# A change to a kernel

A Trainium2 kernel in raw Bass. Each change is traced through the code before it is run; then its result is given, and at the end why.

## The inputs

The reference program's inputs, by name, type and shape:

~~~text
L0_attn_x: float32 [2, 4096, 512]
L0_attn_A: float32 [128]
L0_attn_Wb: float32 [512, 128]
L0_attn_bb: float32 [128]
L0_attn_Wc: float32 [128, 512]
L0_attn_bc: float32 [512]
L0_attn_Wd: float32 [512, 512]
L0_attn_bd: float32 [512]
L0_attn_Wdelta: float32 [512, 128]
L0_attn_bdelta: float32 [128]
L0_ffn_W_r: float32 [512, 512]
L0_ffn_W_k: float32 [512, 512]
L0_ffn_W_v: float32 [512, 512]
L0_ffn_mu_r: float32 [512]
L0_ffn_mu_k: float32 [512]
~~~

## The kernel

This version passes the check below. Parts that the changes do not touch are left out, as marked.

~~~python
from contextlib import ExitStack
import concourse.bass as bass
from concourse import mybir
ALU = mybir.AluOpType
ACT = mybir.ActivationFunctionType
F32 = mybir.dt.float32
F32R = mybir.dt.float32r
P = 128
TILE = 512
TB = TILE // P
EPS = 1e-5
CLIP = 20.0
SOFTPLUS_MAX = 30.0
def state_space_mixer_and_channel_mixer(nc, x_in, vectors, bc, bd, w_delta, w_b, w_c, w_d, w_r, w_k, w_v, out):
    NB, T, DM = x_in.shape
    DH = w_c.shape[0]
    CH = DM // P
    NT = NB * T // TILE
    assert NB == 2 and DH == P and DM == 512 and NT % 2 == 0
    x_d = x_in.rearrange("b (n p) d -> p (b n) d", p=P)
    out_d = out.rearrange("b (n p) d -> p (b n) d", p=P)
    with ExitStack() as ctx:
        def sb(name, shape, dt=F32):
            return ctx.enter_context(nc.sbuf_tensor(name, shape, dt))
        def bank(name):
            return ctx.enter_context(nc.psum_tensor(name, [P, 512], F32))
        def sem(name):
            return ctx.enter_context(nc.semaphore(name))
        wdelta_hi, wdelta_lo = sb("wdelta_hi", [P, CH, DH], F32R), sb("wdelta_lo", [P, CH, DH], F32R)
        wb_hi, wb_lo = sb("wb_hi", [P, CH, DH], F32R), sb("wb_lo", [P, CH, DH], F32R)
        wc_hi, wc_lo = sb("wc_hi", [P, DM], F32R), sb("wc_lo", [P, DM], F32R)
        wd_hi, wd_lo = sb("wd_hi", [P, CH, DM], F32R), sb("wd_lo", [P, CH, DM], F32R)
        wr_hi, wr_lo = sb("wr_hi", [P, CH, DM], F32R), sb("wr_lo", [P, CH, DM], F32R)
        wk_hi, wk_lo = sb("wk_hi", [P, CH, DM], F32R), sb("wk_lo", [P, CH, DM], F32R)
        wv_hi, wv_lo = sb("wv_hi", [P, CH, DM], F32R), sb("wv_lo", [P, CH, DM], F32R)
        bias_rows = sb("bias_rows", [P, DM], F32R)
        ones = sb("ones", [P, P], F32R)
        ident = sb("ident", [P, P])
        vecs = sb("vecs", [P, vectors.shape[1]])
        x = sb("x", [P, 2, TB, DM])
        x1 = sb("x1", [P, 2, TB, DM])
        xn = sb("xn", [P, TB, DM])
        xT_hi, xT_lo = sb("xT_hi", [P, CH, TILE], F32R), sb("xT_lo", [P, CH, TILE], F32R)
        x1n = sb("x1n", [P, TB, DM])
        x1T = sb("x1T", [P, CH, TILE + 1])
        mix_hi, mix_lo = sb("mix_hi", [P, CH, TILE], F32R), sb("mix_lo", [P, CH, TILE], F32R)
        ka_hi, ka_lo = sb("ka_hi", [P, CH, TILE], F32R), sb("ka_lo", [P, CH, TILE], F32R)
        sig = sb("sig", [P, TB, DM])
        relu = sb("relu", [P, 2, TILE])
        mixf = sb("mixf", [P, CH, TILE])
# ... lines 51 to 54 left out
        h_hi, h_lo = sb("h_hi", [P, TILE], F32R), sb("h_lo", [P, TILE], F32R)
        smalls = sb("smalls", [P, 4 * 2 * 6 + 4 * TB * 5 + 3 * TB + 2 * CH + 2 + 2 * NB + NB * CH])
# ... lines 57 to 76 left out
        kr_bank = [bank("kr0"), bank("kr1")]
        z_bank, b_bank = bank("zb"), bank("bb")
        av_bank = [bank("av0"), bank("av1"), z_bank, b_bank]
        tr_bank = [bank("tr0"), bank("tr1")]
        s_vec, s_w = sem("vectors_loaded"), [sem(f"weight{i}_loaded") for i in range(9)]
        s_stored = [sem("stored_even"), sem("stored_odd")]
        s_ident, s_const, s_asoft = sem("ident_ready"), sem("constants_ready"), sem("a_softplus")
        s_wsplit, s_whi, s_bias = sem("weights_split"), sem("weight_hi"), sem("bias_rows")
        s_krv_hi, s_krv_split = sem("krv_weight_hi"), sem("krv_weights_split")
        nmp = [sem(f"ln{i + 1}_mean_rstd") for i in range(4)]
        s_x0 = [sem(f"x_tile0_block{tb}_loaded") for tb in range(TB)]
        s_xl = [sem("x_loaded_even"), sem("x_loaded_odd")]
# ... lines 89 to 92 left out
        delta_done, a_done, cum_done, cumc_done = sem("delta_done"), sem("a_done"), sem("cum_done"), sem("cum_carried")
        c_done, dc_done, g_done, bbar_done = sem("clip_done"), sem("step_done"), sem("decay_done"), sem("bbar_done")
        col0_done, h_done, hhi_done, h_split = sem("cum_col0"), sem("h_done"), sem("h_hi_done"), sem("h_split")
        relu_done, kahi_done, sq_done, ka_split = sem("relu_done"), sem("ka_hi_done"), sem("square_done"), sem("ka_split")
        bn1, mv1, bn2, mv2 = sem("bn1"), sem("mv1"), sem("bn2"), sem("mv2")
        bn3, mv3, bn4, mv4 = sem("bn3"), sem("mv3"), sem("bn4"), sem("mv4")
# ... lines 99 to 101 left out
        xn_done, xhi_done, xlo_done = sem("xn_done"), sem("xT_hi_done"), sem("xT_lo_done")
        u2_done, x1_done, x1n_done, evac_done = sem("u2_done"), sem("x1_done"), sem("x1n_done"), sem("x1T_done")
        x1c_done = sem("x1T_col0")
        prev_done, mixf_done, mixhi_done, mix_split = sem("prev_scaled"), sem("mixf_done"), sem("mix_hi_done"), sem("mix_split")
        sig_done, w_done, u4_done, y_done = sem("sig_done"), sem("w_done"), sem("u4_done"), sem("y_done")
        block = ctx.enter_context(nc.Block())
        def run(eng, first, step, last):
            first()
            step(1, 1, 0, True)
            with eng.Fori(1, NT // 2 - 1) as i:
                step(2 * i, 0, i, True)
                step(2 * i + 1, 1, i, True)
            step(NT - 2, 0, NT // 2 - 1, eng is not nc.sync)
            step(NT - 1, 1, NT // 2 - 1, False)
            last()
        WEIGHTS = [(w_delta, x1n[:, 0, :]), (w_b, x1n[:, 1, :]), (w_d, x1[:, 0, :, :]), (w_c, x1n[:, 2, :]),
                   (bc, x1n[:, 3, :]), (bd, relu[:, 0, :]), (w_k, x1[:, 1, :, :]), (w_r, sig[:, :, :]), (w_v, mixf[:, :, :])]
        STAGED = [s for _, s in WEIGHTS]
        SPLITS = [0, 1, 2, 3]
        KRV = [(wk_hi, wk_lo), (wr_hi, wr_lo), (wv_hi, wv_lo)]
        CONSTANTS = 10
        V_ORDER = [2, 3, 0, 1]
        @block.sync
        def _(sp):
            def load_x(par, block):
                sp.dma_start(x[:, par, :, :], x_d[:, bass.ds(block + par * T // P, TB), :]).then_inc(s_xl[par], 16)
            def load_weight(n):
                src, dst = WEIGHTS[n]
                sp.dma_start(dst, src).then_inc(s_w[n], 16)
            for tb in range(TB):
                sp.dma_start(x[:, 0, tb, :], x_d[:, tb, :]).then_inc(s_x0[tb], 16)
            sp.dma_start(vecs[:, :], vectors).then_inc(s_vec, 16)
            for n in range(6):
                load_weight(n)
            load_x(1, 0)
            for n in range(6, 9):
                load_weight(n)
            def step(t, par, j, more):
                if more:
                    sp.wait_ge(x1_done, 4 * t + 4)
                    load_x(par, (j + 1) * TB)
                sp.wait_ge(y_done, 4 * t)
                sp.dma_start(out_d[:, bass.ds((j + par - 1) * TB + (1 - par) * T // P, TB), :],
                             x1[:, 1 - par, :, :]).then_inc(s_stored[1 - par], 16)
            def first():
                sp.wait_ge(x1_done, 4)
                load_x(0, TB)
            run(sp, first, step, lambda: None)
            for n, tb in enumerate(V_ORDER):
                sp.wait_ge(y_done, 4 * NT - 3 + n)
                sp.dma_start(out_d[:, NT * TB - TB + tb, :], x1[:, 1, tb, :]).then_inc(s_stored[1], 16)
            sp.wait_ge(s_stored[0], 16 * NT // 2)
            sp.wait_ge(s_stored[1], 16 * (NT // 2 - 1 + TB))
        @block.tensor
        def _(pe):
            def three(dst, pairs, first=True, last=True):
                for n, (a_hi, a_lo, b_hi, b_lo) in enumerate(pairs):
                    pe.matmul(dst, a_hi, b_hi, start=first and n == 0, stop=False)
                    pe.matmul(dst, a_hi, b_lo, start=False, stop=False)
                    mm = pe.matmul(dst, a_lo, b_hi, start=False, stop=last and n == len(pairs) - 1)
                return mm
            def cols(w, c, m):
                return w[:, c, m * P:(m + 1) * P]
            def proj(t, z_free, b_free):
                pe.wait_ge(xlo_done, 4 * t + 4)
                if z_free is not None:
                    pe.wait_ge(*z_free)
                three(z_bank[:, :], [(wdelta_hi[:, c, :], wdelta_lo[:, c, :], xT_hi[:, c, :], xT_lo[:, c, :])
                                     for c in range(CH)]).then_inc(z_ready, 1)
                if b_free is not None:
                    pe.wait_ge(*b_free)
                three(b_bank[:, :], [(wb_hi[:, c, :], wb_lo[:, c, :], xT_hi[:, c, :], xT_lo[:, c, :])
                                     for c in range(CH)]).then_inc(b_ready, 1)
            def att_x(t, tb):
                if tb == 0 and (not isinstance(t, int) or t >= 2):
                    pe.wait_ge(w_done, 4 * t - 4)
                pe.matmul(av_bank[tb][:, :], ones[:, :], bias_rows[:, :], start=True, stop=False)
                three(av_bank[tb][:, :], [(cols(xT_hi, c, tb), cols(xT_lo, c, tb), wd_hi[:, c, :], wd_lo[:, c, :])
                                          for c in range(CH)], first=False, last=False)
            def att_h(t, tb):
                if tb == 0:
                    pe.wait_ge(h_split, t + 1)
                hs = slice(tb * P, (tb + 1) * P)
                three(av_bank[tb][:, :], [(h_hi[:, hs], h_lo[:, hs], wc_hi[:, :], wc_lo[:, :])],
                      first=False).then_inc(att_ready, 1)
            def att(t, t1_next):
                for tb in range(TB):
                    att_x(t, tb)
                    att_h(t, tb)
                    if t1_next:
                        t1(t + 1, tb)
            def t1(t, tb, after_t2=True):
                pe.wait_ge(xn_done, 4 * t + tb + 1)
                if tb >= 2:
                    pe.wait_ge(xlo_done, 4 * t + tb - 1)
                elif after_t2:
                    pe.wait_ge(evac_done, 4 * (t - 2) + 3 + tb)
                for c in range(CH):
                    mm = pe.transpose(tr_bank[tb % 2][:, c * P:(c + 1) * P], xn[:, tb, c * P:(c + 1) * P], ident[:, :])
                mm.then_inc(t1_ready, 1)
            def t2(t, tb, after_t1):
                pe.wait_ge(x1n_done, 4 * t + tb + 1)
                if tb >= 2:
                    pe.wait_ge(evac_done, 4 * t + tb - 1)
                elif after_t1:
                    pe.wait_ge(xlo_done, 4 * t + 7 + tb)
                else:
                    pe.wait_ge(evac_done, 4 * t - 1 + tb)
                for c in range(CH):
                    mm = pe.transpose(tr_bank[tb % 2][:, c * P:(c + 1) * P], x1n[:, tb, c * P:(c + 1) * P], ident[:, :])
                mm.then_inc(t2_ready, 1)
            def k_product(u):
                pe.wait_ge(mix_split, 8 * u + 4)
                pe.wait_ge(sig_done, 4 * u)
                for f in range(CH):
                    if f >= 2:
                        pe.wait_ge(relu_done, 4 * u + f - 1)
                    three(kr_bank[f % 2][:, :], [(cols(wk_hi, c, f), cols(wk_lo, c, f), mix_hi[:, c, :], mix_lo[:, c, :])
                                                 for c in range(CH)]).then_inc(k_ready, 1)
            def r_product(u, tb):
                if tb == 0:
                    pe.wait_ge(mix_split, 8 * u + 8)
                if tb < 2:
                    pe.wait_ge(relu_done, 4 * u + 3 + tb)
                else:
                    pe.wait_ge(sig_done, 4 * u + tb - 1)
                three(kr_bank[tb % 2][:, :], [(cols(mix_hi, c, tb), cols(mix_lo, c, tb), wr_hi[:, c, :], wr_lo[:, c, :])
                                              for c in range(CH)]).then_inc(r_ready, 1)
            def v_product(u, tb, after_att=True):
                if tb == V_ORDER[0]:
                    pe.wait_ge(ka_split, 4 * u + 4)
                    if after_att:
                        pe.wait_ge(u2_done, 4 * u + 8)
                    else:
                        pe.wait_ge(w_done, 4 * u)
                three(av_bank[tb][:, :], [(cols(ka_hi, f, tb), cols(ka_lo, f, tb), wv_hi[:, f, :], wv_lo[:, f, :])
                                              for f in range(CH)]).then_inc(v_ready, 1)
            def first():
                pe.wait_ge(s_ident, 2)
                for tb in range(TB):
                    t1(0, tb, after_t2=False)
                pe.wait_ge(s_wsplit, 2)
                proj(0, None, None)
                pe.wait_ge(s_wsplit, 4)
                pe.wait_ge(s_const, CONSTANTS)
                att_x(0, 0)
                att_x(0, 1)
                pe.wait_ge(s_wsplit, 5)
                att_h(0, 0)
                att_h(0, 1)
                att_x(0, 2)
                att_h(0, 2)
                t1(1, 0, after_t2=False)
                t1(1, 1, after_t2=False)
                att_x(0, 3)
                att_h(0, 3)
                t1(1, 2)
                t1(1, 3)
                proj(1, (u2_done, 3), (u2_done, 4))
                t2(0, 0, after_t1=True)
                t2(0, 1, after_t1=True)
                att_x(1, 0)
                t2(0, 2, after_t1=True)
                t2(0, 3, after_t1=True)
                att_x(1, 1)
            def step(t, par, j, more):
                u = t - 1
                if isinstance(t, int) and t == 1:
                    pe.wait_ge(s_krv_split, 1)
                    k_product(u)
                    att_h(t, 0)
                    t1(t + 1, 0)
                    att_h(t, 1)
                    t1(t + 1, 1)
                    for tb in (2, 3):
                        att_x(t, tb)
                        att_h(t, tb)
                        t1(t + 1, tb)
                    pe.wait_ge(s_krv_split, 3)
                else:
                    proj(t, (w_done, 4 * t - 7), (w_done, 4 * t - 6))
                    k_product(u)
                    att(t, t1_next=more)
                r_product(u, 0)
                r_product(u, 1)
                t2(t, 0, more)
                t2(t, 1, more)
                r_product(u, 2)
                r_product(u, 3)
                t2(t, 2, more)
                t2(t, 3, more)
                for tb in V_ORDER:
                    v_product(u, tb)
            def last():
                u = NT - 1
                k_product(u)
                for tb in range(TB):
                    r_product(u, tb)
                for tb in V_ORDER:
                    v_product(u, tb, after_att=False)
            run(pe, first, step, last)
        @block.scalar
        def _(act):
# ... lines 305 to 310 left out
            def decay(t):
                act.wait_ge(dc_done, t + 1)
                nc.scalar.activation(soft[:, :], soft[:, :], ACT.Exp).then_inc(g_done, 1)
            def k_square(u, f):
                if f == 0:
                    act.wait_ge(ka_split, 4 * u)
                if f >= 2:
                    act.wait_ge(ka_split, 4 * u + f - 1)
                act.wait_ge(k_ready, 4 * u + f + 1)
                nc.scalar.activation(relu[:, f % 2, :], kr_bank[f % 2][:, :], ACT.Relu).then_inc(relu_done, 1)
                act.wait_ge(relu_done, 4 * u + f + 1)
                nc.scalar.activation(ka_hi[:, f, :], relu[:, f % 2, :], ACT.Square).then_inc(kahi_done, 1)
            def normalise(out_ap, in_ap, kind, tb):
                return nc.scalar.activation(out_ap, in_ap, ACT.Identity, bias=nmr[:, kind, tb:tb + 1],
                                            scale=rstd[:, kind, tb:tb + 1])
            def xn_block(t, tb):
                if isinstance(t, int) and t < 2:
                    if tb % 2 == 0:
                        act.wait_ge(nm[0], 2 * t + tb // 2 + 1)
                elif tb == 0:
                    act.wait_ge(nm[0], t + 3)
                normalise(xn[:, tb, :], x[:, t_parity[0], tb, :], 0, tb).then_inc(xn_done, 1)
            def xT_hi_block(t, tb):
                act.wait_ge(t1_ready, 4 * t + tb + 1)
                nc.scalar.copy(xT_hi[:, :, tb * P:(tb + 1) * P],
                               tr_bank[tb % 2][:, :].rearrange("p (c k) -> p c k", c=CH)).then_inc(xhi_done, 1)
            def u2_block(t, par, j, tb):
                if tb == 0:
                    act.wait_ge(s_stored[par], 16 * j)
                if tb % 2 == 0:
                    act.wait_ge(nm[1], 2 * t + tb // 2 + 1)
                normalise(x1[:, par, tb, :], av_bank[tb][:, :], 1, tb).then_inc(u2_done, 1)
            def sigmoid(u, tb):
                if tb == 0:
                    act.wait_ge(y_done, 4 * u)
                act.wait_ge(r_ready, 4 * u + tb + 1)
                nc.scalar.activation(sig[:, tb, :], kr_bank[tb % 2][:, :], ACT.Sigmoid).then_inc(sig_done, 1)
            def x1T_block(t, par, tb):
                psum = tr_bank[tb % 2][:, :].rearrange("p (c k) -> p c k", c=CH)
                if tb == 0:
                    act.wait_ge(mixf_done, 8 * t)
                    nc.scalar.copy(x1T[:, :, 0], x1T_carry[:, par, :]).then_inc(x1c_done, 1)
                act.wait_ge(t2_ready, 4 * t + tb + 1)
                if tb == TB - 1:
                    nc.scalar.copy(x1T_carry[:, par, :], psum[:, :, P - 1]).then_inc(x1c_done, 1)
                nc.scalar.copy(x1T[:, :, 1 + tb * P:1 + (tb + 1) * P], psum).then_inc(evac_done, 1)
            def scale_prev(u, for_r, c):
                if not for_r and c == 0:
                    act.wait_ge(evac_done, 4 * u + 4)
                    act.wait_ge(mix_split, 8 * u)
                elif for_r:
                    act.wait_ge(mix_split, 8 * u + c + 1)
                nc.scalar.mul(mixf[:, c, :], x1T[:, c, 0:TILE],
                              (nmu_r if for_r else nmu_k)[:, c:c + 1]).then_inc(prev_done, 1)
            def u4_block(u, tb):
                if isinstance(u, int) and u == NT - 1:
                    act.wait_ge(nm[3], 2 * u + V_ORDER.index(tb) + 1)
                elif tb % 2 == 0:
                    act.wait_ge(nm[3], 2 * u + V_ORDER.index(tb) // 2 + 1)
                normalise(sig[:, tb, :], sig[:, tb, :], 3, tb).then_inc(u4_done, 1)
            def weight_hi(n):
                act.wait_ge(s_w[6 + n], 16)
                nc.scalar.copy(KRV[n][0][:, :, :], STAGED[6 + n]).then_inc(s_krv_hi, 1)
            t_parity = [0]
            def first():
                act.preload_act_table_set("natural_log_exp_and_others")
                for tb in range(TB):
                    xn_block(0, tb)
                for tb in range(TB):
                    xT_hi_block(0, tb)
                act.wait_ge(s_asoft, 1)
                nc.scalar.activation(a_tmp[:, 0:1], a_tmp[:, 0:1], ACT.Exp).then_inc(s_asoft, 1)
                act.wait_ge(s_asoft, 2)
                nc.scalar.activation(a_tmp[:, 0:1], a_tmp[:, 0:1], ACT.Ln, bias=1.0).then_inc(s_asoft, 1)
                weight_hi(0)
                softplus_exp_log(0)
                weight_hi(1)
                decay(0)
                t_parity[0] = 1
                for tb in range(TB):
                    xn_block(1, tb)
                weight_hi(2)
                xT_hi_block(1, 0)
                xT_hi_block(1, 1)
                u2_block(0, 0, 0, 0)
                u2_block(0, 0, 0, 1)
                xT_hi_block(1, 2)
                xT_hi_block(1, 3)
                u2_block(0, 0, 0, 2)
                u2_block(0, 0, 0, 3)
                for tb in range(TB):
                    x1T_block(0, 0, tb)
                act.wait_ge(s_krv_split, 3)
                act.wait_ge(s_const, CONSTANTS)
                for c in range(CH):
                    scale_prev(0, 0, c)
            def step(t, par, j, more):
                u = t - 1
                t_parity[0] = 1 - par
                softplus_exp_log(t)
                if not isinstance(t, int) or t >= 2:
                    u4_block(t - 2, 0)
                    u4_block(t - 2, 1)
                k_square(u, 0)
                scale_prev(u, 1, 0)
                scale_prev(u, 1, 1)
                k_square(u, 1)
                decay(t)
                scale_prev(u, 1, 2)
                scale_prev(u, 1, 3)
                k_square(u, 2)
                if more:
                    xn_block(t + 1, 0)
                    xn_block(t + 1, 1)
                k_square(u, 3)
                if more:
                    xn_block(t + 1, 2)
                    xn_block(t + 1, 3)
                if more:
                    for tb in range(3):
                        xT_hi_block(t + 1, tb)
                u2_block(t, par, j, 0)
                u2_block(t, par, j, 1)
                if more:
                    xT_hi_block(t + 1, 3)
                sigmoid(u, 0)
                u2_block(t, par, j, 2)
                u2_block(t, par, j, 3)
                sigmoid(u, 1)
                x1T_block(t, par, 0)
                x1T_block(t, par, 1)
                sigmoid(u, 2)
                sigmoid(u, 3)
                x1T_block(t, par, 2)
                x1T_block(t, par, 3)
                for c in range(CH):
                    scale_prev(t, 0, c)
                u4_block(u, 2)
                u4_block(u, 3)
            def last():
                u = NT - 1
                u4_block(u - 1, 0)
                u4_block(u - 1, 1)
                for f in range(CH):
                    k_square(u, f)
                    scale_prev(u, 1, f)
                for tb in range(TB):
                    sigmoid(u, tb)
                for tb in V_ORDER:
                    u4_block(u, tb)
            run(act, first, step, last)
        @block.vector
        def _(dve):
            v = nc.vector
            def norm_stats(kind, tb, in_ap, bn, done, n):
                v.bn_stats(stats[:, kind, tb % 2, :], in_ap).then_inc(bn, 1)
                dve.drain()
                v.bn_aggr(mv[:, kind, tb, :], stats[:, kind, tb % 2, :]).then_inc(done, 1)
            def ln1_block(t, par, tb):
                norm_stats(0, tb, x[:, par, tb, :], bn1, mv1, 4 * t + tb)
            def ln1_stats(t, par, j):
                dve.wait_ge(s_xl[par], 16 * (j + par))
                for tb in range(TB):
                    ln1_block(t, par, tb)
            def xT_lo_block(t, tb):
                dve.wait_ge(xhi_done, 4 * t + tb + 1)
                ks = slice(tb * P, (tb + 1) * P)
                v.tensor_tensor(xT_lo[:, :, ks], tr_bank[tb % 2][:, :].rearrange("p (c k) -> p c k", c=CH),
                                xT_hi[:, :, ks].bitcast(F32), ALU.subtract).then_inc(xlo_done, 1)
            def softplus_clamp(t):
                dve.wait_ge(z_ready, t + 1)
                v.tensor_scalar(soft[:, :], z_bank[:, :], bdelta_v, SOFTPLUS_MAX, ALU.add, ALU.min).then_inc(zc_done, 1)
            def log_decay(t, par):
                dve.wait_ge(l_done, t + 1)
# ... lines 485 to 509 left out
            def k_lo(u, f):
                dve.wait_ge(kahi_done, 4 * u + f + 1)
                v.tensor_tensor(relu[:, f % 2, :], relu[:, f % 2, :], relu[:, f % 2, :], ALU.mult).then_inc(sq_done, 1)
                dve.wait_ge(sq_done, 4 * u + f + 1)
                v.tensor_tensor(ka_lo[:, f, :], relu[:, f % 2, :], ka_hi[:, f, :].bitcast(F32), ALU.subtract).then_inc(ka_split, 1)
            def mix(u, for_r, c):
                mu = (mu_r if for_r else mu_k)[:, c:c + 1]
                dve.wait_ge(prev_done, 8 * u + 4 * for_r + c + 1)
                v.scalar_tensor_tensor(mixf[:, c, :], x1T[:, c, 1:], mu, mixf[:, c, :], ALU.mult, ALU.add).then_inc(mixf_done, 1)
            def mix_split_chunk(u, for_r, c):
                n = 8 * u + 4 * for_r + c
                dve.wait_ge(mixf_done, n + 1)
                if c == 0:
                    dve.wait_ge(k_ready if for_r else r_ready, 4 * u + 4 * for_r)
                v.tensor_copy(mix_hi[:, c, :], mixf[:, c, :]).then_inc(mixhi_done, 1)
                dve.wait_ge(mixhi_done, n + 1)
                v.tensor_tensor(mix_lo[:, c, :], mixf[:, c, :], mix_hi[:, c, :].bitcast(F32), ALU.subtract).then_inc(mix_split, 1)
            def ln2_stats(t, tb):
                dve.wait_ge(att_ready, 4 * t + tb + 1)
                norm_stats(1, tb, av_bank[tb][:, :], bn2, mv2, 4 * t + tb)
            def ln3_stats(t, par, tb):
                dve.wait_ge(x1_done, 4 * t + tb + 1)
                norm_stats(2, tb, x1[:, par, tb, :], bn3, mv3, 4 * t + tb)
            def x1n_block(t, par, tb):
                if tb == 0:
                    dve.wait_ge(t2_ready, 4 * t)
                if tb % 2 == 0:
                    dve.wait_ge(rs[2], 2 * t + tb // 2 + 1)
                v.tensor_scalar(x1n[:, tb, :], x1[:, par, tb, :], mv[:, 2, tb, 0:1], rstd[:, 2, tb:tb + 1],
                                ALU.subtract, ALU.mult).then_inc(x1n_done, 1)
            def gate(u, n):
                tb = V_ORDER[n]
                if n == 0:
                    dve.wait_ge(sig_done, 4 * u + 4)
                dve.wait_ge(v_ready, 4 * u + n + 1)
                v.tensor_tensor(sig[:, tb, :], av_bank[tb][:, :], sig[:, tb, :], ALU.mult).then_inc(w_done, 1)
                dve.wait_ge(w_done, 4 * u + n + 1)
                norm_stats(3, tb, sig[:, tb, :], bn4, mv4, 4 * u + n)
            def y_add_last(n):
                tb = V_ORDER[n]
                dve.wait_ge(u4_done, 4 * NT - 3 + n)
                v.tensor_tensor(x1[:, 1, tb, :], x1[:, 1, tb, :], sig[:, tb, :], ALU.add).then_inc(y_done, 1)
            def split(n, hi, lo):
                stage = STAGED[n]
                dve.wait_ge(s_w[n], 16)
                v.tensor_copy(hi, stage).then_inc(s_whi, 1)
                dve.wait_ge(s_whi, SPLITS.index(n) + 1)
                v.tensor_tensor(lo, stage, hi.bitcast(F32), ALU.subtract).then_inc(s_wsplit, 1)
            def first():
# ... lines 559 to 599 left out
                    ln1_block(1, 1, tb)
                ln2_stats(0, 0)
                ln2_stats(0, 1)
                xT_lo_block(1, 0)
                xT_lo_block(1, 1)
                ln2_stats(0, 2)
                ln3_stats(0, 0, 0)
                ln3_stats(0, 0, 1)
                xT_lo_block(1, 2)
                ln2_stats(0, 3)
                xT_lo_block(1, 3)
                x1n_block(0, 0, 0)
                x1n_block(0, 0, 1)
                ln3_stats(0, 0, 2)
# ... lines 614 to 616 left out
                x1n_block(0, 0, 3)
                for c in range(CH):
                    mix(0, 0, c)
                    mix_split_chunk(0, 0, c)
            def step(t, par, j, more):
                u = t - 1
                if not isinstance(t, int) or t > 1:
                    softplus_clamp(t)
                if more:
                    ln1_stats(t + 1, 1 - par, j + par)
                log_decay(t, par)
                k_lo(u, 0)
                recurrence(t, par)
                k_lo(u, 1)
                mix(u, 1, 0)
                mix(u, 1, 1)
                k_lo(u, 2)
                mix(u, 1, 2)
                mix(u, 1, 3)
                k_lo(u, 3)
                mix_split_chunk(u, 1, 0)
                ln2_stats(t, 0)
                if more:
                    xT_lo_block(t + 1, 0)
                mix_split_chunk(u, 1, 1)
                ln2_stats(t, 1)
                mix_split_chunk(u, 1, 2)
                if more:
                    xT_lo_block(t + 1, 1)
                mix_split_chunk(u, 1, 3)
                ln2_stats(t, 2)
                if more:
                    xT_lo_block(t + 1, 2)
                ln3_stats(t, par, 0)
                ln2_stats(t, 3)
                ln3_stats(t, par, 1)
                if more:
                    xT_lo_block(t + 1, 3)
                x1n_block(t, par, 0)
                x1n_block(t, par, 1)
                ln3_stats(t, par, 2)
                ln3_stats(t, par, 3)
                x1n_block(t, par, 2)
                x1n_block(t, par, 3)
                if more:
                    for c in range(CH):
                        mix(t, 0, c)
                        mix_split_chunk(t, 0, c)
                        gate(u, c)
                else:
                    for c in range(CH):
                        mix(t, 0, c)
                        mix_split_chunk(t, 0, c)
                    for n in range(TB):
                        gate(u, n)
            def last():
                u = NT - 1
                for f in range(CH):
                    k_lo(u, f)
                    mix(u, 1, f)
                for c in range(CH):
                    mix_split_chunk(u, 1, c)
                for n in range(TB):
                    gate(u, n)
                    if n:
                        y_add_last(n - 1)
                y_add_last(TB - 1)
            run(dve, first, step, last)
        @block.gpsimd
        def _(pool):
            g = nc.gpsimd
            def scales(kind, tb, blocks, ready, n_ready, n):
                s = slice(tb, tb + blocks)
                pool.wait_ge(ready, n_ready)
                g.tensor_tensor(vare[:, kind, s], mv[:, kind, s, 1], epsilon[:, 0:blocks], ALU.add).then_inc(ve[kind], 1)
                pool.wait_ge(ve[kind], n + 1)
                g.tensor_tensor(rstd[:, kind, s], vare[:, kind, s], mhalf[:, 0:blocks], ALU.pow).then_inc(rs[kind], 1)
                if kind == 2:
                    return
                pool.wait_ge(rs[kind], n + 1)
                g.tensor_tensor(nmr[:, kind, s], mv[:, kind, s, 0], rstd[:, kind, s], ALU.mult).then_inc(nmp[kind], 1)
                pool.wait_ge(nmp[kind], n + 1)
                g.tensor_tensor(nmr[:, kind, s], nmr[:, kind, s], minus1[:, 0:blocks], ALU.mult).then_inc(nm[kind], 1)
            def ln1_pairs(t):
                for pair in range(2):
                    scales(0, 2 * pair, 2, mv1, 4 * t + 2 * pair + 2, 2 * t + pair)
            def weight_lo(n):
                pool.wait_ge(s_krv_hi, n + 1)
                g.tensor_tensor(KRV[n][1][:, :, :], STAGED[6 + n], KRV[n][0][:, :, :].bitcast(F32),
                                ALU.subtract).then_inc(s_krv_split, 1)
            def x1_scales(t, pair):
                scales(1, 2 * pair, 2, mv2, 4 * t + 2 * pair + 2, 2 * t + pair)
            def x1_add(t, par, tb):
                pool.wait_ge(u2_done, 4 * t + tb + 1)
                g.tensor_tensor(x1[:, par, tb, :], x1[:, par, tb, :], x[:, par, tb, :], ALU.add).then_inc(x1_done, 1)
            def x1n_scales(t, pair):
                scales(2, 2 * pair, 2, mv3, 4 * t + 2 * pair + 2, 2 * t + pair)
            def y_scales(u, pair):
                scales(3, V_ORDER[2 * pair], 2, mv4, 4 * u + 2 * pair + 2, 2 * u + pair)
            def y_add(u, par, n):
                tb = V_ORDER[n]
                pool.wait_ge(u4_done, 4 * u + n + 1)
                g.tensor_tensor(x1[:, par, tb, :], x1[:, par, tb, :], sig[:, tb, :], ALU.add).then_inc(y_done, 1)
            def x1_tile(t, par):
                x1_scales(t, 0)
                x1_add(t, par, 0)
                x1_add(t, par, 1)
                x1_scales(t, 1)
                x1n_scales(t, 0)
                x1_add(t, par, 2)
                x1_add(t, par, 3)
                x1n_scales(t, 1)
            def y_tile(u, par):
                for pair in range(2):
                    y_scales(u, pair)
                    y_add(u, par, 2 * pair)
                    y_add(u, par, 2 * pair + 1)
            def first():
                g.memset(ident[:, :], 0.0).then_inc(s_ident, 1)
                pool.wait_ge(s_ident, 1)
                g.affine_select(out=ident[:, :], in_=ident[:, :], compare_op=ALU.not_equal, fill=1.0, base=0,
                                pattern=[[-1, P]], channel_multiplier=1).then_inc(s_ident, 1)
                pool.wait_ge(s_const, 8)
                ln1_pairs(0)
                weight_lo(0)
                weight_lo(1)
                ln1_pairs(1)
                weight_lo(2)
                x1_tile(0, 0)
            def step(t, par, j, more):
                if more:
                    scales(0, 0, TB, mv1, 4 * t + 8, t + 3)
                x1_tile(t, par)
                y_tile(t - 1, 1 - par)
            def last():
                for n in range(TB):
                    scales(3, V_ORDER[n], 1, mv4, 4 * (NT - 1) + n + 1, 2 * (NT - 1) + n)
            run(pool, first, step, last)
def kernel(**inputs):
# ... lines 756 to 761 left out
    def chunked(w):
        return w.reshape(w.shape[0] // 128, 128, w.shape[1]).transpose(1, 0, 2)
    def rows(b):
        return _np.broadcast_to(b[None, :], (128, b.shape[0]))
# ... lines 766 to 775 left out
    args = {k: nc.dram_tensor(f"in_{k}_dram", v.shape, _mybir.dt.from_np(v.dtype), kind="ExternalInput").ap()
            for k, v in arrays.items()}
    out = nc.dram_tensor("out_dram", a["x"].shape, _mybir.dt.float32, kind="ExternalOutput").ap()
# ... lines 779 to 783 left out
~~~

## The check

Each version is built for the chip and then run in the instruction-level simulator with its race detector on. The run must end, and the outputs must be finite and agree with the reference within bounds. A version can fail by a data race, a semaphore race, a deadlock, NaN or inf, wrong values, a read of memory that it has not written, or a refusal by the build. The simulator fills memory that was never written with NaN and refuses most reads of bytes that still belong to an earlier tile.

## Change 1, to the kernel above

~~~diff
--- before.py
+++ after.py
@@ -82,7 +82,7 @@
         s_stored = [sem("stored_even"), sem("stored_odd")]
         s_ident, s_const, s_asoft = sem("ident_ready"), sem("constants_ready"), sem("a_softplus")
         s_wsplit, s_whi, s_bias = sem("weights_split"), sem("weight_hi"), sem("bias_rows")
-        s_krv_hi, s_krv_split = sem("krv_weight_hi"), sem("krv_weights_split")
+        s_kr_hi, s_kr_split = sem("kr_weight_hi"), sem("kr_weights_split")
         nmp = [sem(f"ln{i + 1}_mean_rstd") for i in range(4)]
         s_x0 = [sem(f"x_tile0_block{tb}_loaded") for tb in range(TB)]
         s_xl = [sem("x_loaded_even"), sem("x_loaded_odd")]
@@ -117,10 +117,12 @@
         WEIGHTS = [(w_delta, x1n[:, 0, :]), (w_b, x1n[:, 1, :]), (w_d, x1[:, 0, :, :]), (w_c, x1n[:, 2, :]),
                    (bc, x1n[:, 3, :]), (bd, relu[:, 0, :]), (w_k, x1[:, 1, :, :]), (w_r, sig[:, :, :]), (w_v, mixf[:, :, :])]
         STAGED = [s for _, s in WEIGHTS]
-        SPLITS = [0, 1, 2, 3]
-        KRV = [(wk_hi, wk_lo), (wr_hi, wr_lo), (wv_hi, wv_lo)]
+        SPLITS = [0, 1, 2, 3, 8]
+        KR = [(wk_hi, wk_lo), (wr_hi, wr_lo)]
         CONSTANTS = 10
         V_ORDER = [2, 3, 0, 1]
+        def gated(u, tb):
+            return (xn if isinstance(u, int) and u == NT - 1 else sig)[:, tb, :]
         @block.sync
         def _(sp):
             def load_x(par, block):
@@ -218,22 +220,22 @@
                         pe.wait_ge(relu_done, 4 * u + f - 1)
                     three(kr_bank[f % 2][:, :], [(cols(wk_hi, c, f), cols(wk_lo, c, f), mix_hi[:, c, :], mix_lo[:, c, :])
                                                  for c in range(CH)]).then_inc(k_ready, 1)
-            def r_product(u, tb):
+            def r_product(u, tb, m_hi=mix_hi, m_lo=mix_lo):
                 if tb == 0:
                     pe.wait_ge(mix_split, 8 * u + 8)
                 if tb < 2:
                     pe.wait_ge(relu_done, 4 * u + 3 + tb)
                 else:
                     pe.wait_ge(sig_done, 4 * u + tb - 1)
-                three(kr_bank[tb % 2][:, :], [(cols(mix_hi, c, tb), cols(mix_lo, c, tb), wr_hi[:, c, :], wr_lo[:, c, :])
+                three(kr_bank[tb % 2][:, :], [(cols(m_hi, c, tb), cols(m_lo, c, tb), wr_hi[:, c, :], wr_lo[:, c, :])
                                               for c in range(CH)]).then_inc(r_ready, 1)
             def v_product(u, tb, after_att=True):
                 if tb == V_ORDER[0]:
                     pe.wait_ge(ka_split, 4 * u + 4)
                     if after_att:
                         pe.wait_ge(u2_done, 4 * u + 8)
-                    else:
-                        pe.wait_ge(w_done, 4 * u)
+                if not after_att:
+                    pe.wait_ge(w_done, 4 * u - 3 + V_ORDER.index(tb))
                 three(av_bank[tb][:, :], [(cols(ka_hi, f, tb), cols(ka_lo, f, tb), wv_hi[:, f, :], wv_lo[:, f, :])
                                               for f in range(CH)]).then_inc(v_ready, 1)
             def first():
@@ -260,14 +262,14 @@
                 proj(1, (u2_done, 3), (u2_done, 4))
                 t2(0, 0, after_t1=True)
                 t2(0, 1, after_t1=True)
-                att_x(1, 0)
                 t2(0, 2, after_t1=True)
                 t2(0, 3, after_t1=True)
+                att_x(1, 0)
                 att_x(1, 1)
             def step(t, par, j, more):
                 u = t - 1
                 if isinstance(t, int) and t == 1:
-                    pe.wait_ge(s_krv_split, 1)
+                    pe.wait_ge(s_kr_split, 1)
                     k_product(u)
                     att_h(t, 0)
                     t1(t + 1, 0)
@@ -277,7 +279,8 @@
                         att_x(t, tb)
                         att_h(t, tb)
                         t1(t + 1, tb)
-                    pe.wait_ge(s_krv_split, 3)
+                    pe.wait_ge(s_kr_split, 2)
+                    pe.wait_ge(s_wsplit, 6)
                 else:
                     proj(t, (w_done, 4 * t - 7), (w_done, 4 * t - 6))
                     k_product(u)
@@ -296,7 +299,7 @@
                 u = NT - 1
                 k_product(u)
                 for tb in range(TB):
-                    r_product(u, tb)
+                    r_product(u, tb, xT_hi, xT_lo)
                 for tb in V_ORDER:
                     v_product(u, tb, after_att=False)
             run(pe, first, step, last)
@@ -341,10 +344,10 @@
                     act.wait_ge(nm[1], 2 * t + tb // 2 + 1)
                 normalise(x1[:, par, tb, :], av_bank[tb][:, :], 1, tb).then_inc(u2_done, 1)
             def sigmoid(u, tb):
-                if tb == 0:
+                if tb == 0 and not (isinstance(u, int) and u == NT - 1):
                     act.wait_ge(y_done, 4 * u)
                 act.wait_ge(r_ready, 4 * u + tb + 1)
-                nc.scalar.activation(sig[:, tb, :], kr_bank[tb % 2][:, :], ACT.Sigmoid).then_inc(sig_done, 1)
+                nc.scalar.activation(gated(u, tb), kr_bank[tb % 2][:, :], ACT.Sigmoid).then_inc(sig_done, 1)
             def x1T_block(t, par, tb):
                 psum = tr_bank[tb % 2][:, :].rearrange("p (c k) -> p c k", c=CH)
                 if tb == 0:
@@ -367,10 +370,10 @@
                     act.wait_ge(nm[3], 2 * u + V_ORDER.index(tb) + 1)
                 elif tb % 2 == 0:
                     act.wait_ge(nm[3], 2 * u + V_ORDER.index(tb) // 2 + 1)
-                normalise(sig[:, tb, :], sig[:, tb, :], 3, tb).then_inc(u4_done, 1)
+                normalise(gated(u, tb), gated(u, tb), 3, tb).then_inc(u4_done, 1)
             def weight_hi(n):
                 act.wait_ge(s_w[6 + n], 16)
-                nc.scalar.copy(KRV[n][0][:, :, :], STAGED[6 + n]).then_inc(s_krv_hi, 1)
+                nc.scalar.copy(KR[n][0][:, :, :], STAGED[6 + n]).then_inc(s_kr_hi, 1)
             t_parity = [0]
             def first():
                 act.preload_act_table_set("natural_log_exp_and_others")
@@ -389,18 +392,17 @@
                 t_parity[0] = 1
                 for tb in range(TB):
                     xn_block(1, tb)
-                weight_hi(2)
+                u2_block(0, 0, 0, 0)
+                u2_block(0, 0, 0, 1)
                 xT_hi_block(1, 0)
                 xT_hi_block(1, 1)
-                u2_block(0, 0, 0, 0)
-                u2_block(0, 0, 0, 1)
                 xT_hi_block(1, 2)
                 xT_hi_block(1, 3)
                 u2_block(0, 0, 0, 2)
                 u2_block(0, 0, 0, 3)
                 for tb in range(TB):
                     x1T_block(0, 0, tb)
-                act.wait_ge(s_krv_split, 3)
+                act.wait_ge(s_wsplit, 6)
                 act.wait_ge(s_const, CONSTANTS)
                 for c in range(CH):
                     scale_prev(0, 0, c)
@@ -445,17 +447,22 @@
                 x1T_block(t, par, 3)
                 for c in range(CH):
                     scale_prev(t, 0, c)
-                u4_block(u, 2)
-                u4_block(u, 3)
+                if more:
+                    u4_block(u, 2)
+                    u4_block(u, 3)
             def last():
                 u = NT - 1
-                u4_block(u - 1, 0)
-                u4_block(u - 1, 1)
-                for f in range(CH):
+                scale_prev(u, 1, 0)
+                scale_prev(u, 1, 1)
+                k_square(u, 0)
+                scale_prev(u, 1, 2)
+                scale_prev(u, 1, 3)
+                for f in range(1, CH):
                     k_square(u, f)
-                    scale_prev(u, 1, f)
                 for tb in range(TB):
                     sigmoid(u, tb)
+                for tb in V_ORDER:
+                    u4_block(u - 1, tb)
                 for tb in V_ORDER:
                     u4_block(u, tb)
             run(act, first, step, last)
@@ -516,14 +523,14 @@
                 mu = (mu_r if for_r else mu_k)[:, c:c + 1]
                 dve.wait_ge(prev_done, 8 * u + 4 * for_r + c + 1)
                 v.scalar_tensor_tensor(mixf[:, c, :], x1T[:, c, 1:], mu, mixf[:, c, :], ALU.mult, ALU.add).then_inc(mixf_done, 1)
-            def mix_split_chunk(u, for_r, c):
+            def mix_split_chunk(u, for_r, c, hi=mix_hi, lo=mix_lo):
                 n = 8 * u + 4 * for_r + c
                 dve.wait_ge(mixf_done, n + 1)
-                if c == 0:
+                if c == 0 and hi is mix_hi:
                     dve.wait_ge(k_ready if for_r else r_ready, 4 * u + 4 * for_r)
-                v.tensor_copy(mix_hi[:, c, :], mixf[:, c, :]).then_inc(mixhi_done, 1)
+                v.tensor_copy(hi[:, c, :], mixf[:, c, :]).then_inc(mixhi_done, 1)
                 dve.wait_ge(mixhi_done, n + 1)
-                v.tensor_tensor(mix_lo[:, c, :], mixf[:, c, :], mix_hi[:, c, :].bitcast(F32), ALU.subtract).then_inc(mix_split, 1)
+                v.tensor_tensor(lo[:, c, :], mixf[:, c, :], hi[:, c, :].bitcast(F32), ALU.subtract).then_inc(mix_split, 1)
             def ln2_stats(t, tb):
                 dve.wait_ge(att_ready, 4 * t + tb + 1)
                 norm_stats(1, tb, av_bank[tb][:, :], bn2, mv2, 4 * t + tb)
@@ -542,13 +549,13 @@
                 if n == 0:
                     dve.wait_ge(sig_done, 4 * u + 4)
                 dve.wait_ge(v_ready, 4 * u + n + 1)
-                v.tensor_tensor(sig[:, tb, :], av_bank[tb][:, :], sig[:, tb, :], ALU.mult).then_inc(w_done, 1)
+                v.tensor_tensor(gated(u, tb), av_bank[tb][:, :], gated(u, tb), ALU.mult).then_inc(w_done, 1)
                 dve.wait_ge(w_done, 4 * u + n + 1)
-                norm_stats(3, tb, sig[:, tb, :], bn4, mv4, 4 * u + n)
+                norm_stats(3, tb, gated(u, tb), bn4, mv4, 4 * u + n)
             def y_add_last(n):
                 tb = V_ORDER[n]
                 dve.wait_ge(u4_done, 4 * NT - 3 + n)
-                v.tensor_tensor(x1[:, 1, tb, :], x1[:, 1, tb, :], sig[:, tb, :], ALU.add).then_inc(y_done, 1)
+                v.tensor_tensor(x1[:, 1, tb, :], x1[:, 1, tb, :], gated(NT - 1, tb), ALU.add).then_inc(y_done, 1)
             def split(n, hi, lo):
                 stage = STAGED[n]
                 dve.wait_ge(s_w[n], 16)
@@ -600,6 +607,7 @@
                     ln1_block(1, 1, tb)
                 ln2_stats(0, 0)
                 ln2_stats(0, 1)
+                split(8, wv_hi[:, :, :], wv_lo[:, :, :])
                 xT_lo_block(1, 0)
                 xT_lo_block(1, 1)
                 ln2_stats(0, 2)
@@ -648,8 +656,8 @@
                 if more:
                     xT_lo_block(t + 1, 2)
                 ln3_stats(t, par, 0)
+                ln3_stats(t, par, 1)
                 ln2_stats(t, 3)
-                ln3_stats(t, par, 1)
                 if more:
                     xT_lo_block(t + 1, 3)
                 x1n_block(t, par, 0)
@@ -658,24 +666,21 @@
                 ln3_stats(t, par, 3)
                 x1n_block(t, par, 2)
                 x1n_block(t, par, 3)
-                if more:
-                    for c in range(CH):
-                        mix(t, 0, c)
-                        mix_split_chunk(t, 0, c)
+                for c in range(CH):
+                    mix(t, 0, c)
+                    mix_split_chunk(t, 0, c)
+                    if more:
                         gate(u, c)
-                else:
-                    for c in range(CH):
-                        mix(t, 0, c)
-                        mix_split_chunk(t, 0, c)
-                    for n in range(TB):
-                        gate(u, n)
             def last():
                 u = NT - 1
-                for f in range(CH):
-                    k_lo(u, f)
-                    mix(u, 1, f)
                 for c in range(CH):
-                    mix_split_chunk(u, 1, c)
+                    mix(u, 1, c)
+                    mix_split_chunk(u, 1, c, xT_hi, xT_lo)
+                    if c:
+                        k_lo(u, c - 1)
+                k_lo(u, CH - 1)
+                for n in range(TB):
+                    gate(u - 1, n)
                 for n in range(TB):
                     gate(u, n)
                     if n:
@@ -701,9 +706,9 @@
                 for pair in range(2):
                     scales(0, 2 * pair, 2, mv1, 4 * t + 2 * pair + 2, 2 * t + pair)
             def weight_lo(n):
-                pool.wait_ge(s_krv_hi, n + 1)
-                g.tensor_tensor(KRV[n][1][:, :, :], STAGED[6 + n], KRV[n][0][:, :, :].bitcast(F32),
-                                ALU.subtract).then_inc(s_krv_split, 1)
+                pool.wait_ge(s_kr_hi, n + 1)
+                g.tensor_tensor(KR[n][1][:, :, :], STAGED[6 + n], KR[n][0][:, :, :].bitcast(F32),
+                                ALU.subtract).then_inc(s_kr_split, 1)
             def x1_scales(t, pair):
                 scales(1, 2 * pair, 2, mv2, 4 * t + 2 * pair + 2, 2 * t + pair)
             def x1_add(t, par, tb):
@@ -721,8 +726,8 @@
                 x1_scales(t, 0)
                 x1_add(t, par, 0)
                 x1_add(t, par, 1)
+                x1n_scales(t, 0)
                 x1_scales(t, 1)
-                x1n_scales(t, 0)
                 x1_add(t, par, 2)
                 x1_add(t, par, 3)
                 x1n_scales(t, 1)
@@ -741,7 +746,6 @@
                 weight_lo(0)
                 weight_lo(1)
                 ln1_pairs(1)
-                weight_lo(2)
                 x1_tile(0, 0)
             def step(t, par, j, more):
                 if more:
~~~

### Trace

1. Hunks in order.
- Semaphores renamed `s_kr_hi`, `s_kr_split`.
- `SPLITS` gains 8, `KR` drops w_v, and `gated` selects `xn` for tile NT-1, else `sig`.
- `r_product` takes m_hi/m_lo; `v_product(after_att=False)` waits w_done per block.
- PE first: `att_x(1, 0)` moves after t2(0,3).
- PE step 1 waits s_kr_split 2 and s_wsplit 6.
- PE last multiplies from `xT_hi, xT_lo`.
- `sigmoid` drops the y_done wait for NT-1; sigmoid and u4 use `gated`.
- `weight_hi` uses KR; ACT first loses weight_hi(2), moves u2(0,0..1) earlier and waits s_wsplit 6.
- ACT step skips u4(u,2..3) without `more`; ACT last is reordered.
- `mix_split_chunk` takes hi/lo; gate and y_add_last use `gated`.
- DVE first adds split(8); the step swaps ln3(t,1) and ln2(t,3) and defers gate(NT-2); last is rebuilt.
- Pool: weight_lo(2) is removed, and x1n_scales(t,0) moves before x1_scales(t,1).

2. w_v split. Does every reader of `wv_*` and writer of `mixf` see it finished? split(8) waits `s_w[8]` 16, copies `mixf` to wv_hi, waits s_whi `SPLITS.index(8) + 1` = 5, then subtracts and increments s_wsplit. Part of DVE `first` is left out, so the s_whi and s_wsplit totals before it are not fully visible. The old PE wait of 5 for w_c fits a new total of 6. ACT waits 6 before scale_prev(0) writes `mixf`; PE waits 6 before v_product(0). The shapes agree, since TILE = DM = 512. The printed lines close this.

3. The removed wait s_krv_split 3 on ACT also ordered Pool's read of w_k in `x1[:, 1]` before u2(1) writes there. Is that lost? PE waits s_kr_split 1 before k_product(0) and att_h(1,0); att_ready then reaches DVE, Pool through mv2, and ACT through nm[1]. It remains ordered. For w_r in `sig`, PE waits s_kr_split 2 before r_product(0,0), and sigmoid(0,0) waits r_ready 1. Closed.

4. Start-up deadlock? ACT u2(0,0) needs nm[1] 1, hence mv2 2, which DVE produces before split(8). ACT then gives xhi 5 and 6, so DVE xT_lo(1,0..1) runs. PE t1(1,2) needs xlo 5. Pool x1n_scales(0,0) needs mv3 2; DVE ln3(0,0..1) needs x1_done 1 and 2, which follow u2_done 2. Then xT_lo(1,2) and ln2(0,3) give mv2 4 for x1_scales(0,1). PE t2(0,2) needs x1n_done 3 and evac_done 1, neither of which needs att_x(1,0). av0 for att_x(1,0) is free by u2_done 3 in proj(1). No cycle appears.

5. Middle trip, t = 2. DVE ln3(2,1) needs x1_done 10, which follows u2_done 10. ACT reaches u2(2,1) after xT_hi(3,2), whose t1_ready 15 needs xlo_done 13, produced earlier by DVE. Pool x1n_scales(2,0) gets mv3 10 from ln3(2,1), ahead of ln2(2,3), and x1_scales(2,1) follows with mv2 12. The swaps touch different kinds of stats and mv. Closed.

6. Tail, `xT_*` reuse with u = NT-1. DVE writes xT_hi after ln2_stats(NT-1,3), which waited att_ready 4*NT. The Trainium skill (TensorE page) states that matmuls start and complete in program order, so proj and att_x reads of xT are over. r_product waits mix_split 8u+8, and chunks 0..3 increment to exactly that. Closed.

7. Tail, ka and mixf. scale_prev(u,1,c) waits mix_split 8u+c+1, covering the earlier readers of mixf[c]. k_square(2) and k_square(3) wait ka_split 4u+1 and 4u+2. DVE k_lo(0) follows chunk 1 and k_lo(1) follows chunk 2, and none needs a later ACT item. The ka_hi overwrite is covered by k_ready 4u+1, issued by PE after v_product(u-1). Closed.

8. Tail banks and gated data. v_product(NT-1, V_ORDER[n]) waits w_done 4u-3+n, which only shows that gate(NT-2,n) finished its multiply. That is the last reader of av_bank for that block, since bn_stats reads `sig`. `xn` is free of t1 readers once r_ready arrives. Bank and data close.

9. Question: what else did the removed `act.wait_ge(y_done, 4 * u)` order? Each gate ends in norm_stats, whose `v.bn_aggr(mv[:, kind, tb, :], ...)` writes mv for kind 3, indexed by tb alone. The split of `smalls`, `4 * TB * 5`, fits mv (2), vare, rstd and nmr for four kinds, with no copy per tile. Pool reads it in `y_scales`: `mv[:, kind, s, 1]`, then `mv[:, kind, s, 0]`.
Before the change, gate(NT-1,0) waited sig_done 4u+4; sigmoid(NT-1,0) waited y_done 4u, which Pool raised only after both y_scales(NT-2). So those reads preceded the overwrite.

10. The same pair after the change. Take NT = 4 as an illustration: u = 3.
- Pool, y_scales(2,0): waits mv4 10, then reads mv[:,3,2:4,1]; waits rs[3]; reads mv[:,3,2:4,0].
- DVE last: gate(2,0..3), raising mv4 to 12 and w_done to 12; then gate(3,0).
- gate(3,0) waits sig_done 16, v_ready 13 and w_done 13. sigmoid(3,*) waits only r_ready. v_product(3,2) waits ka_split 16 and w_done 9. r_product waits mix_split, relu_done and sig_done.
- gate(3,0) then writes mv[:,3,2,:].
None of these waits comes from a Pool increment made after y_scales(2,0) began.

11. Could another wait on the path carry it? ACT's u4(NT-2,*) waits nm[3], but it stands after all sigmoids, and DVE first observes u4_done in y_add_last(0), waiting 4*NT-3, after gate(NT-1,1). So the mv writes of gate(NT-1,0) and gate(NT-1,1), blocks 2 and 3, have no order against Pool's reads of NT-2. The mv4 waits order only the reads after their own writes. Nothing orders the reverse direction.

12. Remaining: nmr and rstd for kind 3 are rewritten by Pool last after y_tile(NT-2) waited u4_done for all four blocks, so ACT's reads are over. The counts 2*(NT-1)+n stay aligned. Final u4 order 2,3,0,1 matches u4_done. Closed.

13. Weighing: staging, start-up, banks and tail counts close. The fault is the kind-3 `mv` slot of blocks 2 and 3, overwritten by DVE for tile NT-1 while Pool's reads for NT-2 are unordered with it. It is unordered in the program, though several DVE instructions usually separate the accesses in time. No earlier deadlock or value fault is found. The forecast is a data race, with the left-out s_whi/s_wsplit lines as the smaller uncertainty.

Verdict before the run: it fails with a data race (chance of passing: 14 in 100).

### Result

The version failed with a data race.

~~~text
RaceCondition: Single-core race (core 0)
WRITE(smalls) without proper synchronization with prior op READ(smalls) which is Pool instruction #506, but this WRITE is only synchronized with Pool instructions through #505.
Prior Instruction I-4320 :  PL TensorTensor wait:S[mv4]>=58 out=[dt.float32@smalls_set+94:[[162, 128], [1, 2]]] in=[dt.float32@smalls_set+77:[[162, 128], [2, 2]], dt.float32@smalls_set+132:[[162, 128], [1, 2]]] op=AluOpType.add  update:S[ln4_vare]++1
Current Instruction I-3859 : DVE BNStatsAggregate out=[dt.float32@smalls_set+76:[[162, 128], [1, 2]]] in=[dt.float32@smalls_set+36:[[162, 128], [1, 6]]]  update:S[mv4]++1
~~~

## Trying a fix

Steps 9 to 11 found this. `mv4` 58 gives NT = 16: y_scales(14, 0) reads `smalls` from +77; gate(15, 0) writes block 2 at +76. DVE must wait for Pool's last `mv` read, marked by `nmp[3]`, in `last`, where the removed `y_done` order is missing.

~~~diff
--- before.py
+++ after.py
@@ -683,4 +683,5 @@
                     gate(u - 1, n)
                 for n in range(TB):
+                    dve.wait_ge(nmp[3], 2 * u - 1 + n // 2)
                     gate(u, n)
                     if n:
~~~

With u = 15 the waits are 29, 29, 30, 30, the counts after the `nmult` reads of y_scales(14, 0) and y_scales(14, 1), here `nmp[3]`. Their `mv4` needs, 58 and 60, are met by gate(14, 1) and gate(14, 3), already issued. Pool's y_add needs u4(14, tb), which ACT reaches after sigmoids that need no gate of tile 15, so no cycle appears. A second fault in the rebuilt tail or in left-out lines remains the smaller risk. Chance of passing: 90 in 100.

The patched version passed the check.

The pass confirms that the added waits on `nmp[3]` remove the race and close no cycle in the check; the patched version was not run on a chip. The patch cures the fault and keeps the change. Only the first wait, for 29, adds order. The second asks for the same count. The two for 30 come after `y_add_last(0)`, whose `u4_done` 61 already follows Pool's `nmp[3]` 31. The first wait also holds the multiply and `bn_stats` of `gate(15, 0)`, though only `bn_aggr` needs it, which gives up some possible overlap; waiting just before `bn_aggr` would also order it. The forecast's "`nmult` reads" names nothing printed: these are the `ALU.mult` reads.

## Why change 1 failed

The deciding rule is from the code and the message: a write needs a wait that covers the earlier read on the other engine. Before the change `sigmoid(15, 0)` supplied it, by waiting `y_done` 60 ahead of the `sig_done` that `gate(15, 0)` waits for. The Trainium skill's architecture page says engines synchronise only through semaphores, so on a chip a late Pool could read tile 15's statistics. How likely that is was not measured; neither version was run on a chip.

The trace in hindsight. Steps 9 to 11 decided it, and they hold. Recounted for NT = 16: `v_product(15, 2)` waits `w_done` 57; `gate(15, 0)` waits `sig_done` 64, `v_ready` 61 and `w_done` 61; the first DVE wait on `u4_done` is 61, after `gate(15, 1)`. None of these orders the write after Pool's read. The message names block 2; the trace's block 3 is the same gap, and the patched version covers both. Step 2 rested partly on left-out lines of `first`; the failure message does not concern its count of 5 for `s_whi`, and the patched version passed with those lines unchanged. Step 13's remark that several DVE instructions usually lie between the accesses is a timing guess. The results leave that open.

To carry over. When a last-tile special case moves a data buffer and drops its wait, list every small buffer that the same wait protected, here the `mv` statistics indexed by kind and block with no copy per tile, and find another wait that orders their readers on the other engine before the next write.
